# A change to a kernel

A Trainium2 kernel in Tile. Each change is traced through the code before it is run; then its result is given, and at the end why.

## The inputs

From the reference program:

~~~python
kernel_name = 'mk_seq_postln_d1_jaxref_r4_c9e7ab'
_drawn_inputs = setup_inputs
def setup_inputs(seed: int=0):
    np.random.seed(seed)
    _w = jnp.asarray
    def _L0_attn_setup():
        import jax, jax.numpy as jnp
        import numpy as np
        B, T, D_MODEL, D_STATE = (8, 512, 256, 64)
        key = jax.random.key(seed)
        ks = jax.random.split(key, 11)
        def lecun(k, shape):
            fan_in = shape[0]
            return jax.random.normal(k, shape, jnp.float32) / jnp.sqrt(jnp.float32(fan_in))
        return {'x': jax.random.normal(ks[0], (B, T, D_MODEL), jnp.float32), 'W_in': lecun(ks[1], (D_MODEL, D_STATE)), 'b_in': jnp.zeros((D_STATE,), jnp.float32), 'W_gate': lecun(ks[2], (D_MODEL, D_MODEL)), 'b_gate': jnp.zeros((D_MODEL,), jnp.float32), 'A': lecun(ks[3], (D_STATE, D_STATE)), 'Bm': lecun(ks[4], (D_STATE, D_STATE)), 'C': lecun(ks[5], (D_MODEL, D_STATE)), 'D': lecun(ks[6], (D_MODEL, D_STATE)), 'W_out': lecun(ks[7], (D_MODEL, D_MODEL)), 'b_out': jnp.zeros((D_MODEL,), jnp.float32)}
    _L0_attn_in = _L0_attn_setup()
    def _L0_ffn_setup():
        import jax, jax.numpy as jnp
        import numpy as np
        def _binarize(w):
            alpha = jax.lax.stop_gradient(jnp.mean(jnp.abs(w), axis=1, keepdims=True))
            bw = alpha * jnp.sign(w)
            return w + jax.lax.stop_gradient(bw - w)
        key = jax.random.key(seed)
        k1, k2, k3, k4, k5 = jax.random.split(key, 5)
        D, H = (256, 1024)
        x = jax.random.normal(k1, (64, 196, D), dtype=jnp.float32)
        w1 = jax.random.normal(k2, (H, D), dtype=jnp.float32) * 0.02
        b1 = jax.random.normal(k3, (H,), dtype=jnp.float32) * 0.02
        w2 = jax.random.normal(k4, (D, H), dtype=jnp.float32) * 0.02
        b2 = jax.random.normal(k5, (D,), dtype=jnp.float32) * 0.02
        return {'x': x, 'w1': w1, 'b1': b1, 'w2': w2, 'b2': b2}
    _L0_ffn_in = _L0_ffn_setup()
    _d = {'L0_attn_x': _L0_attn_in['x'], 'L0_attn_W_in': _L0_attn_in['W_in'], 'L0_attn_b_in': _L0_attn_in['b_in'], 'L0_attn_W_gate': _L0_attn_in['W_gate'], 'L0_attn_b_gate': _L0_attn_in['b_gate'], 'L0_attn_A': _L0_attn_in['A'], 'L0_attn_Bm': _L0_attn_in['Bm'], 'L0_attn_C': _L0_attn_in['C'], 'L0_attn_D': _L0_attn_in['D'], 'L0_attn_W_out': _L0_attn_in['W_out'], 'L0_attn_b_out': _L0_attn_in['b_out'], 'L0_ffn_w1': _L0_ffn_in['w1'], 'L0_ffn_b1': _L0_ffn_in['b1'], 'L0_ffn_w2': _L0_ffn_in['w2'], 'L0_ffn_b2': _L0_ffn_in['b2']}
    _x0 = _d['L0_attn_x']
    _d['L0_attn_x'] = jax.random.normal(jax.random.fold_in(jax.random.key(seed), 1), (2, 4096, 256), dtype=_x0.dtype)
    del _x0
    return _d
def setup_inputs(seed=0):
    import zlib
    import numpy as np
    out = dict(_drawn_inputs(seed))
    spreads = {'L0_attn_b_in': (0.0, 0.52), 'L0_attn_b_gate': (0.0, 0.727), 'L0_attn_b_out': (0.0, 0.1)}
    factors = {'L0_ffn_b1': 8.0, 'L0_ffn_b2': 2.923}
    for name, (base, spread) in spreads.items():
        noise = np.random.default_rng([zlib.crc32(name.encode()), seed]).standard_normal(out[name].shape)
        drawn = base * np.exp(spread * noise) if base else spread * noise
        out[name] = jnp.asarray(drawn.astype(out[name].dtype))
    for name, factor in factors.items():
        out[name] = (out[name] * factor).astype(out[name].dtype)
    return out
~~~

## The kernel

This version passes the check below.

~~~python
from contextlib import ExitStack
import concourse.bass as bass
import concourse.tile as tile
from concourse import mybir
from concourse._compat import with_exitstack
from concourse.masks import make_identity
FP = mybir.dt.float32
FR = mybir.dt.float32r
I32 = mybir.dt.int32
AF = mybir.ActivationFunctionType
ALU = mybir.AluOpType
AX = mybir.AxisListType
PSUM = bass.MemoryType.PSUM
P = 128
B, T, DM, S, H = 2, 4096, 256, 64, 1024
KD = DM // P
KH = H // P
SEG = 64
L = T // SEG
WARM = 48
N = 512
W = B * SEG
SPC = N // W
NC = L // SPC
TB = N // P
EPS = 1e-5
TOL = 2.0**-20
TGB = 9
XTB = 8
EARLY = 500
TOP, LOW = slice(0, S), slice(S, P)
@with_exitstack
def gated_recurrence_then_binary_ffn(
    ctx: ExitStack,
    tc: tile.TileContext,
    x: bass.AP,
    xT: bass.AP,
    W_in_AB: bass.AP,
    biases: bass.AP,
    W_gate: bass.AP,
    CD: bass.AP,
    W_out: bass.AP,
    b_out: bass.AP,
    w1: bass.AP,
    w1T: bass.AP,
    w2T: bass.AP,
    b2: bass.AP,
    out: bass.AP,
):
    nc = tc.nc
    cp = ctx.enter_context(tc.tile_pool(name="const", bufs=1))
    xp = ctx.enter_context(tc.tile_pool(name="xin", bufs=2))
    wk = ctx.enter_context(tc.tile_pool(name="work", bufs=2))
    sm = ctx.enter_context(tc.tile_pool(name="small", bufs=4))
    p_s = ctx.enter_context(tc.tile_pool(name="p_s", bufs=1, space=PSUM))
    p_m = ctx.enter_context(tc.tile_pool(name="p_m", bufs=1, space=PSUM))
    p_1 = ctx.enter_context(tc.tile_pool(name="p_1", bufs=3, space=PSUM))
    p_2 = ctx.enter_context(tc.tile_pool(name="p_2", bufs=1, space=PSUM))
    st = cp.tile([P, L + 1, B, SEG], FP, name="st")
    h_of, u_of = st[TOP], st[LOW]
    wab = cp.tile([P, KD * S + P], FP, name="wab")
    w_in = [wab[:, bass.ts(k, S)] for k in range(KD)]
    ab = wab[:, KD * S :]
    cd = cp.tile([P, DM], FP, name="cd")
    w_gate = cp.tile([P, KD, DM], FP, name="w_gate")
    w_out = cp.tile([P, KD, DM], FP, name="w_out")
    sg1 = cp.tile([P, KD, H], FR, name="sg1")
    sg2 = cp.tile([P, KH, DM], FR, name="sg2")
    bias_c = cp.tile([P, 1 + KD + KH], FP, name="bias_c")
    bin_c = bias_c[:, 0:1]
    b1_c = bias_c[:, 1 + KD :]
    bg_c = cp.tile([P, KD], FP, name="bg_c")
    al1 = cp.tile([P, KH], FP, name="al1")
    al2 = wk.tile([P, 2, DM], FP, tag="hlo", name="al2", bufs=3)
    bo_r = cp.tile([P, DM], FP, name="bo_r")
    b2_r = cp.tile([P, DM], FP, name="b2_r")
    al2_r = cp.tile([P, DM], FP, name="al2_r")
    ident = cp.tile([P, P], FP, name="ident")
    ones = cp.tile([P, P], FP, name="ones")
    neg_half = cp.tile([P, TB], FP, name="neg_half")
    cnt = cp.tile([P, 2], FP, name="cnt")
    flag = cp.tile([1, 1], I32, name="flag")
    flag_f = cp.tile([1, 1], FP, name="flag_f")
    x_tiles = {}
    def load_xT(c, pieces=1):
        x_tiles[c] = xp.tile([P, KD, N], FP, tag="xt", name=f"xt{c}", bufs=XTB)
        for k in range(pieces):
            cut = slice(k * KD // pieces, (k + 1) * KD // pieces)
            nc.sync.dma_start(out=x_tiles[c][:, cut, :], in_=xT[c][:, cut, :])
    FIRST = (L - WARM) // SPC
    nc.gpsimd.memset(ones, 1.0)
    nc.gpsimd.memset(ab[:, S:], 0.0)
    nc.scalar.dma_start(out=wab[:, : KD * S + S], in_=W_in_AB)
    load_xT(FIRST, KD)
    nc.scalar.dma_start(out=bias_c, in_=biases)
    nc.sync.dma_start(out=w_gate, in_=W_gate)
    nc.gpsimd.memset(h_of[:, L - WARM, :, :], 0.0)
    nc.gpsimd.memset(h_of[:, 0, :, 0:1], 0.0)
    nc.gpsimd.memset(cnt, 0.0)
    nc.gpsimd.memset(neg_half, -0.5)
    make_identity(nc, ident)
    nc.scalar.activation(flag_f, neg_half[0:1, 0:1], AF.Gelu)
    nc.vector.tensor_scalar(bg_c, bias_c[:, 1 : 1 + KD], 0.5, None, ALU.mult)
    def u_of_chunks(*chunks):
        n = N * len(chunks) // 2
        parts = [(chunks[0], 0), (chunks[1], 0) if len(chunks) == 2 else (chunks[0], 1)]
        ps = p_1.tile([P, N], FP, tag="h", name=f"ps_u{chunks[0]}")
        for k in range(KD):
            for (c, i), r in zip(parts, (LOW, TOP)):
                nc.tensor.matmul(
                    ps[r, :n],
                    w_in[k],
                    x_tiles[c][:, k, bass.ts(i, n)],
                    start=k == 0,
                    stop=k == KD - 1,
                    skip_group_check=True,
                )
        for (c, i), r in zip(parts, (LOW, TOP)):
            to = u_of[:, bass.ds(c * SPC + i * n // W, n // W)].rearrange("p j b k -> p (j b k)")
            if r is TOP and c == FIRST:
                nc.scalar.activation(to, ps[r, :n], AF.Identity, bias=bin_c[r, :])
            else:
                nc.vector.tensor_scalar(to, ps[r, :n], bin_c[r, :], None, ALU.add)
        have_u.update(chunks)
        yield
    p_h = p_s.tile([P, W], FP, name="ps_s")
    def idle_products(n):
        for _ in range(n):
            nc.tensor.matmul(p_h, ones, ones, start=True, stop=True)
    def steps(j):
        nc.tensor.matmul(p_h, ab, st[:, j].rearrange("p b k -> p (b k)"), start=True, stop=True)
        nc.scalar.activation(h_of[:, j + 1].rearrange("p b k -> p (b k)"), p_h[TOP, :], AF.Tanh)
    def first_states():
        nc.scalar.copy(h_of[:, 0, :, 1:SEG], h_of[:, L, :, 0 : SEG - 1])
    def compare():
        d = cp.tile([S, B, SEG - 1], FP, name="d")
        nc.vector.tensor_sub(d, h_of[:, L, :, 0 : SEG - 1], h_of[:, 0, :, 1:SEG])
        yield
        nc.vector.tensor_mul(d, d, d)
        yield
        nc.vector.tensor_scalar(d, d, TOL * TOL, None, ALU.is_le)
        yield
        nc.vector.tensor_reduce(cnt[TOP, 0:1], d, AX.XY, ALU.add)
        yield
    def count():
        ps = p_1.tile([P, N], FP, tag="h", name="ps_cnt")
        nc.tensor.matmul(ps[0:1, 0:1], ones[:, 0:1], cnt[:, 0:1], start=True, stop=True)
        nc.vector.tensor_copy(flag, ps[0:1, 0:1])
    def load_weights():
        nc.sync.dma_start(out=cd, in_=CD)
        nc.sync.dma_start(out=w_out, in_=W_out)
        nc.sync.dma_start(out=bo_r, in_=b_out.partition_broadcast(P))
        nc.sync.dma_start(out=b2_r, in_=b2.partition_broadcast(P))
    def halve_weights():
        nc.vector.tensor_scalar(w_out, w_out, 0.5, None, ALU.mult)
        nc.vector.tensor_scalar(bo_r, bo_r, 0.5, None, ALU.mult)
    def signs(dst, src, nm):
        for i in range(2):
            neg = wk.tile([P, N], FP, tag="xlo", name=f"neg{nm}_{i}")
            nc.vector.tensor_scalar(neg, src[:, bass.ts(i, N)], 0.0, None, ALU.is_lt)
            nc.vector.scalar_tensor_tensor(
                dst[:, bass.ts(i, N)], src[:, bass.ts(i, N)], 0.0, neg, ALU.is_gt, ALU.subtract
            )
    w_tiles = {}
    def load_w(n):
        half = bass.ts(n % 2, KH // 2)
        if n < 2:
            t = wk.tile([P, H], FP, tag="h", name=f"w1t{n}")
            nc.sync.dma_start(out=t, in_=w1T[:, n, :])
            t2 = wk.tile([P, KH // 2, DM], FP, tag="xhi", name=f"w1n{n}")
            nc.sync.dma_start(out=t2, in_=w1[:, half, :])
            w_tiles[n] = t, t2
        else:
            t = wk.tile([P, KH // 2, DM], FP, tag="h", name=f"w2t{n}")
            nc.sync.dma_start(out=t, in_=w2T[:, half, :])
            w_tiles[n] = t, None
    def prepare_w(n):
        half = bass.ts(n % 2, KH // 2)
        t, t2 = w_tiles[n]
        if n < 2:
            nc.vector.tensor_reduce(al1[:, half], t2, AX.X, ALU.add, apply_absolute_value=True)
            nc.vector.tensor_scalar(al1[:, half], al1[:, half], 1.0 / DM, None, ALU.mult)
            signs(sg1[:, n, :], t, f"a{n}")
        else:
            nc.vector.tensor_reduce(
                al2[:, n % 2, :],
                t.rearrange("p j d -> p d j"),
                AX.X,
                ALU.add,
                apply_absolute_value=True,
            )
            if n == 3:
                nc.vector.tensor_add(al2[:, 0, :], al2[:, 0, :], al2[:, 1, :])
            signs(
                sg2[:, half, :].rearrange("p j d -> p (j d)"),
                t.rearrange("p j d -> p (j d)"),
                f"b{n}",
            )
    def mean_w2():
        ps = p_1.tile([P, N], FP, tag="h", name="ps_al2")
        nc.tensor.matmul(ps[:, :DM], ones, al2[:, 0, :], start=True, stop=True)
        nc.vector.tensor_scalar(al2_r, ps[:, :DM], 1.0 / H, None, ALU.mult)
        yield
    class Stats:
        def __init__(self, r, name):
            self.r, self.name = r, name
            self.bs = sm.tile([P, TB, 6], FP, tag="bs", name=f"bs_{name}")
            self.mv = sm.tile([P, TB, 2], FP, tag="mv", name=f"mv_{name}")
            self.rs = sm.tile([P, TB], FP, tag="rs", name=f"rs_{name}")
        def gather(self, blocks):
            for i in blocks:
                nc.vector.bn_stats(self.bs[:, i, :], self.r[:, i, :])
        def merge(self, blocks):
            for i in blocks:
                nc.vector.bn_aggr(self.mv[:, i, :], self.bs[:, i, :])
        def root(self, blocks):
            cut = slice(blocks[0], blocks[-1] + 1)
            rs = self.rs[:, cut]
            nc.vector.tensor_scalar(rs, self.mv[:, cut, 1], EPS, None, ALU.add)
            nc.gpsimd.tensor_tensor(rs, rs, neg_half[:, cut], ALU.pow)
        def shift(self, blocks):
            cut = slice(blocks[0], blocks[-1] + 1)
            self.sh = sm.tile([P, TB], FP, tag="nm", name=f"nm_{self.name}_{blocks[0]}")
            nc.vector.scalar_tensor_tensor(
                self.sh[:, cut], self.mv[:, cut, 0], -1.0, self.rs[:, cut], ALU.mult, ALU.mult
            )
        def apply(self, blocks, engine):
            for i in blocks:
                r, rs = self.r[:, i, :], self.rs[:, i : i + 1]
                if engine is nc.scalar:
                    nc.scalar.activation(r, r, AF.Identity, bias=self.sh[:, i : i + 1], scale=rs)
                else:
                    nc.vector.tensor_scalar(r, r, self.mv[:, i, 0:1], rs, ALU.subtract, ALU.mult)
    def all_stats(r, name):
        st = Stats(r, name)
        for what in (st.gather, st.merge, st.root):
            what(range(TB))
        return st
    waiting = None
    def later(what, *args):
        if waiting is None:
            what(*args)
        else:
            waiting.append((what, args))
            if len(waiting) > 1:
                what, args = waiting.pop(0)
                what(*args)
    def gates(chunks, size, x_of=lambda c: x_tiles[c.c]):
        room = size
        for c in chunks:
            xt_ = x_of(c)
            c.t = wk.tile([P, KD, N], FP, tag="tg", name=f"tg{c.nm}", bufs=TGB)
            for m in range(KD):
                ps = p_1.tile([P, N], FP, tag="h", name=f"ps_g{c.nm}_{m}")
                for k in range(KD):
                    i = 0
                    while i < TB:
                        n = min(room, TB - i)
                        cut = bass.ds(i * P, n * P)
                        nc.tensor.matmul(
                            ps[:, cut],
                            w_gate[:, k, bass.ts(m, P)],
                            xt_[:, k, cut],
                            start=k == 0 and i == 0,
                            stop=k == KD - 1,
                            skip_group_check=True,
                        )
                        i += n
                        room -= n
                        if k == KD - 1 and i == TB:
                            later(c.tanh, m, ps)
                        if room == 0:
                            room = size
                            yield
    class Chunk:
        def __init__(self, c, name, at=lambda a, c: a[c]):
            self.c, self.nm, self.at, self.xt = c, name, at, None
            self.far = False
        def load_x(self):
            self.xt = xp.tile([P, KD, N], FP, tag="xt", name=f"xt_{self.nm}", bufs=XTB)
            nc.sync.dma_start(out=self.xt, in_=self.at(xT, self.c))
        def load_gate_x(self):
            load_xT(self.c)
        def load(self):
            c, nm = self.c, self.nm
            self.hu = xp.tile([P, N], FP, tag="hu", name=f"hu{nm}", bufs=3)
            for r, src in (
                (TOP, h_of[:, bass.ds(c * SPC + 1, SPC)]),
                (LOW, u_of[:, bass.ds(c * SPC, SPC)]),
            ):
                nc.sync.dma_start(out=self.hu[r, :], in_=src.rearrange("p j b k -> p (j b k)"))
        def load_n(self):
            c, nm = self.c, self.nm
            self.xn = xp.tile([P, TB, DM], FP, tag="xn", name=f"xn{nm}", bufs=4)
            nc.sync.dma_start(out=self.xn, in_=self.at(x, c))
        def add_row(self, r, row):
            for i in range(TB):
                nc.gpsimd.tensor_tensor(r[:, i, :], r[:, i, :], row, ALU.add)
        def gate(self):
            yield from gates([self], TB, lambda c: c.xt)
        def tanh(self, m, ps):
            nc.scalar.activation(
                self.t[:, m, :], ps, AF.Tanh, bias=bg_c[:, m : m + 1], scale=0.5
            )
        def mix(self):
            nm, xt_ = self.nm, self.xt
            ps = p_m.tile([P, KD, N], FP, tag="m", name=f"ps_y{nm}")
            for m in range(KD):
                nc.tensor.matmul(
                    ps[:, m, :], cd[:, bass.ts(m, P)], self.hu, start=True, stop=True
                )
                if m < KD - 1:
                    yield
            self.add_row(self.xn, bo_r)
            self.d = wk.tile([P, KD, N], FP, tag="o", name=f"d{nm}", bufs=1)
            nc.vector.tensor_sub(self.d, ps, xt_)
            yield
        def mix_end(self):
            d = self.d
            nc.vector.scalar_tensor_tensor(d, self.t, 1.0, d, ALU.add, ALU.mult)
            yield
            y = self.y = self.t
            nc.vector.scalar_tensor_tensor(y, self.xt, 2.0, d, ALU.mult, ALU.add)
            yield
        def project(self, half, pool=p_m, tag="m"):
            nm = self.nm
            if half == 0:
                self.ps_z = pool.tile([P, TB, DM], FP, tag=tag, name=f"ps_z{nm}")
            last = (half + 1) * TB // 2 - 1
            for i in range(half * TB // 2, last + 1):
                for k in range(KD):
                    nc.tensor.matmul(
                        self.ps_z[:, i, :],
                        self.y[:, k, bass.ts(i, P)],
                        w_out[:, k, :],
                        start=k == 0,
                        stop=k == KD - 1,
                    )
                if i < last:
                    yield
            if half == 1:
                x1 = self.x1 = self.xn
                nc.vector.scalar_tensor_tensor(x1, self.xn, 2.0, self.ps_z, ALU.mult, ALU.add)
                self.st1 = all_stats(x1, f"a{nm}")
            yield
        def shift(self):
            self.st1.shift(range(TB))
            yield
        def norm(self, engine=nc.scalar):
            self.st1.apply(range(TB), engine)
            yield
        def turn(self, apart=False):
            nm = self.nm
            ps = p_m.tile([P, KD, N], FP, tag="m", name=f"ps_t{nm}")
            for k in range(KD):
                for i in range(TB):
                    nc.tensor.transpose(
                        ps[:, k, bass.ts(i, P)], self.x1[:, i, bass.ts(k, P)], ident
                    )
            self.hi = wk.tile([P, KD, N], FR, tag="xhi", name=f"xhi{nm}")
            self.lo = wk.tile([P, KD, N], FR, tag="xlo", name=f"xlo{nm}")
            cuts = [slice(k, k + 1) for k in range(KD)] if apart else [slice(0, KD)]
            for k in cuts:
                nc.scalar.copy(self.hi[:, k, :], ps[:, k, :])
            for k in cuts:
                nc.vector.tensor_sub(self.lo[:, k, :], ps[:, k, :], self.hi[:, k, :].bitcast(FP))
            self.h = {}
            yield
        def blocks(self):
            nm, Q = self.nm, P // 32
            xb = wk.tile([P, DM // 32, TB, 32], FP, tag="xb", name=f"xb{nm}", bufs=1)
            nc.vector.transpose(
                out=xb, in_=self.x1.rearrange("p i (b r) -> p b i r", r=32)
            )
            self.lo = wk.tile([P, KD, N], FR, tag="xlo", name=f"xlo{nm}")
            for a in range(Q):
                for q in range(Q):
                    nc.sync.dma_start(
                        out=self.lo.bitcast(FP)[bass.ts(q, 32), :, bass.ts(a, P)],
                        in_=xb[bass.ts(a, 32), q :: Q, :, :].rearrange("p k i c -> p k (i c)"),
                    )
            yield
        def split(self):
            self.hi = wk.tile([P, KD, N], FR, tag="xhi", name=f"xhi{self.nm}")
            nc.scalar.copy(self.hi, self.lo.bitcast(FP))
            nc.vector.tensor_sub(self.lo, self.lo.bitcast(FP), self.hi.bitcast(FP))
            self.h = {}
            self.far = True
        def rest(self):
            self.add_row(self.x1, b2_r)
            yield
        def up(self, g, apart=False, between=None):
            nm = f"{self.nm}_{g}"
            h = wk.tile([P, 2, N], FP, tag="h", name=f"h{nm}")
            hi = wk.tile([P, 2, N], FR, tag="hhi", name=f"hhi{nm}", bufs=3)
            self.h[g] = h, hi
            for i in range(2):
                j = 2 * g + i
                ps = p_1.tile([P, N], FP, tag="h", name=f"ps_h{nm}_{i}")
                for n, (k, part) in enumerate((k, p) for p in (self.hi, self.lo) for k in range(KD)):
                    nc.tensor.matmul(
                        ps,
                        sg1[:, k, bass.ts(j, P)],
                        part[:, k, :],
                        start=n == 0,
                        stop=n == 2 * KD - 1,
                    )
                to = h[:, i, :]
                if self.far:
                    to = to.rearrange("p (i a c) -> p a i c", a=P // 32, c=32)
                nc.scalar.activation(
                    to,
                    ps.rearrange("p (a i c) -> p a i c", a=P // 32, c=32) if self.far else ps,
                    AF.Gelu,
                    bias=b1_c[:, j : j + 1],
                    scale=al1[:, j : j + 1],
                )
                if i == 0 and between is not None:
                    between()
                if i == 1:
                    for part in range(2) if apart else [slice(0, 2)]:
                        nc.scalar.copy(hi[:, part, :], h[:, part, :])
                yield
        def low(self, g, apart=False):
            h, hi = self.h[g]
            lo = wk.tile([P, 2, N], FR, tag="hlo", name=f"hlo{self.nm}_{g}", bufs=3)
            for i in range(2) if apart else [slice(0, 2)]:
                nc.vector.tensor_sub(lo[:, i, :], h[:, i, :], hi[:, i, :].bitcast(FP))
            self.h[g] = hi, lo
            yield
        def down_tiles(self, apart=False):
            nm = self.nm
            self.ps_o = p_2.tile([P, TB, DM], FP, tag="o", name=f"ps_o{nm}")
            self.banks = [(self.ps_o, tb, tb % 2 == 0) for tb in range(TB)]
            if apart:
                other = p_m.tile([P, TB, DM], FP, tag="m", name=f"ps_p{nm}")
                self.banks = [((self.ps_o, other)[tb % 2], tb // 2 * 2, True) for tb in range(TB)]
        def down_part(self, j, tb):
            ps, i, first = self.banks[tb]
            for part in self.h[j // 2]:
                nc.tensor.matmul(
                    ps[:, i, :],
                    part[:, j % 2, bass.ts(tb, P)],
                    sg2[:, j, :],
                    start=j == 0 and part is self.h[j // 2][0] and first,
                    stop=j == KH - 1 and part is self.h[j // 2][1],
                    skip_group_check=True,
                )
        def scale(self, blocks=range(TB)):
            cut = slice(blocks[0], blocks[-1] + 1)
            if blocks[0] == 0:
                self.o = wk.tile([P, TB, DM], FP, tag="o", name=f"o{self.nm}", bufs=1)
            ps, i, _ = self.banks[blocks[0]]
            row = al2_r.unsqueeze(1).to_broadcast([P, len(blocks), DM])
            nc.vector.tensor_tensor(
                self.o[:, cut, :], ps[:, i : i + len(blocks), :], row, ALU.mult
            )
        def add(self, blocks=range(TB), engine=nc.vector):
            cut = slice(blocks[0], blocks[-1] + 1)
            engine.tensor_tensor(
                self.x1[:, cut, :], self.x1[:, cut, :], self.o[:, cut, :], ALU.add
            )
            yield
        def stats(self):
            self.st2 = all_stats(self.x1, f"b{self.nm}")
            yield
        def store(self, blocks=range(TB), engine=nc.vector, queue=nc.sync):
            cut = slice(blocks[0], blocks[-1] + 1)
            if engine is nc.scalar:
                self.st2.shift(blocks)
            self.st2.apply(blocks, engine)
            queue.dma_start(
                out=self.at(out, self.c)[:, cut, :], in_=self.x1[:, cut, :]
            )
            yield
        def down(self, g, apart=False):
            if g == 0:
                self.down_tiles(apart)
            for i in range(2):
                for tb in range(TB):
                    self.down_part(2 * g + i, tb)
                if i == 0:
                    yield
            if g == KH // 2 - 1:
                self.scale()
            yield
        def down_end(self):
            st2 = self.st2 = Stats(self.x1, f"b{self.nm}")
            def products(tb):
                for j in range(KH // 2, KH):
                    self.down_part(j, tb)
                self.scale(range(tb, tb + 1))
            def add(tb):
                for _ in self.add(range(tb, tb + 1), nc.gpsimd if tb < TB - 1 else nc.vector):
                    pass
            def store(tb, engine):
                cut = slice(tb, tb + 1)
                st2.apply([tb], engine)
                queue = nc.scalar if tb % 2 else nc.sync
                queue.dma_start(out=self.at(out, self.c)[:, cut, :], in_=self.x1[:, cut, :])
            for tb in range(2):
                products(tb)
                add(tb)
            st2.gather([0])
            products(2)
            add(2)
            st2.gather([1])
            st2.merge([0, 1])
            st2.root([0, 1])
            products(3)
            add(3)
            st2.shift([0, 1])
            store(0, nc.scalar)
            store(1, nc.scalar)
            st2.gather([2, 3])
            st2.merge([2, 3])
            st2.root([2, 3])
            store(2, nc.vector)
            store(3, nc.vector)
            yield
        def redo(self):
            self.load_x()
            self.load()
            self.load_n()
            pieces = [self.gate, self.mix, self.mix_end, lambda: self.project(0), lambda: self.project(1)]
            pieces += [self.shift, self.norm, self.turn, self.rest]
            for g in range(KH // 2):
                pieces += [lambda g=g, f=f: f(g) for f in (self.up, self.low, self.down)]
            for piece in pieces + [self.add, self.stats, self.store]:
                for _ in piece():
                    pass
    ch = [Chunk(c, f"{c}") for c in range(NC)]
    COST = {"u": 2000, "gate": 860, "part": 640, "mix": 860, "project": 860, "turn": 860, "up": 860, "down": 860}
    plan = [*range(L - WARM, L), *range(L)]
    done = 0
    since = 0
    have_u = set()
    def ready():
        return done < len(plan) and plan[done] // SPC in have_u
    def next_steps():
        nonlocal done
        steps(plan[done])
        done += 1
        if done == WARM:
            first_states()
        for i in range(3):
            if done == WARM + (i + 1) * SPC:
                ch[i].load()
        for what, args in waiting or ():
            what(*args)
        if waiting:
            waiting.clear()
    def emit(what, pieces, pace=5600):
        nonlocal since
        for _ in pieces:
            since += COST.get(what, 0)
            if since >= pace:
                since = min(since - pace, pace // 2)
                if ready():
                    next_steps()
    def step():
        if ready():
            next_steps()
    def do(i, what, *args, pace=5600):
        if not 0 <= i < len(ch):
            return
        if what == "load":
            need = WARM + (ch[i].c + 1) * SPC
            while done < need:
                next_steps()
            ch[i].load()
        elif what in ("load_n", "load_x", "load_gate_x"):
            getattr(ch[i], what)()
        else:
            emit(what, getattr(ch[i], what)(*args), pace)
    early = gates([ch[i] for i in (4, 5, 6, 7, 0, 1, 2, 3, 8, 9)], 3)
    def parts(n, pace):
        emit("part", (next(early, None) for _ in range(n)), pace)
    ET = mybir.EngineType
    with tc.manual_schedule(engines={ET.PE, ET.Activation, ET.DVE, ET.Pool, ET.SP}):
        waiting = []
        for c in range(FIRST + 1, FIRST + 6):
            load_xT(c)
        idle_products(7)
        emit("u", u_of_chunks(FIRST), 1 << 30)
        since = 0
        pairs = [(5, 6), (7, 8), (9, 10), (11, 12), (13, 14), (), (1, 2)]
        loads = [[10, 11], [12, 13], [14, 15, 0], [1, 2], [3], [], []]
        for n, pair in enumerate(pairs):
            before = 2 if n == 0 else 1
            parts(before, EARLY)
            if pair:
                emit("", u_of_chunks(*pair))
                if pair == (13, 14):
                    emit("", u_of_chunks(15, 0))
                emit("u", [None], EARLY)
            for c in loads[n]:
                load_xT(c)
            if n == 0:
                load_weights()
            if n == 3:
                halve_weights()
            if n >= 5:
                load_xT(n + 3)
                for i in ((0,), (1, 2))[n - 5]:
                    ch[i].load_n()
            for i in range(7 - before):
                if 1 <= n < 5 and i == 0:
                    load_w(n - 1)
                if 2 <= n < 6 and i == 3:
                    prepare_w(n - 2)
                parts(1 if (n, i) != (6, 5) else 0, EARLY)
        assert done >= WARM + SPC, done
        emit("u", u_of_chunks(3), EARLY)
        for i in range(4):
            ch[i].xt = x_tiles[i]
        do(0, "mix", pace=850)
        do(0, "mix_end")
        parts(1, 600)
        assert done >= WARM + 2 * SPC, done
        do(1, "mix", pace=850)
        do(1, "mix_end")
        parts(1, 600)
        do(0, "project", 0, p_2, "o", pace=1700)
        do(0, "project", 1, pace=1700)
        assert done >= WARM + 3 * SPC, done
        do(2, "mix", pace=1700)
        do(0, "shift")
        do(1, "project", 0, p_2, "o", pace=1700)
        do(0, "norm")
        do(1, "project", 1, pace=1700)
        mixed = ch[2].mix_end()
        next(mixed)
        parts(2, 1700)
        while waiting:
            next_steps()
        waiting = None
        do(0, "turn", True)
        emit("", mean_w2())
        do(1, "norm", nc.vector)
        do(0, "rest")
        next(mixed)
        parts(2, 1700)
        for i in (4, 5):
            do(i, "load_x")
        end = len(ch) - 1
        parts_met = compare()
        since = -1 << 40
        late = gates(ch[10:], TB)
        for c in range(end):
            far = 0 < c < end - 1
            if c > 0:
                do(c + 1, "shift")
                do(c + 1, "norm")
                do(c - 1, "low", 3)
                if far:
                    do(c + 1, "blocks")
            do(c, "up", 0)
            step()
            do(c - 1, "down", 2)
            if c > 0:
                do(c + 2, "mix")
                do(c + 2, "mix_end")
            do(c, "low", 0)
            do(c + 3, "load")
            do(c + 6, "load_x")
            if c % 2 == 0:
                do(10 + c // 2, "load_gate_x")
            do(c, "up", 1)
            step()
            do(c - 1, "down", 3)
            def add():
                do(c - 1, "add", range(TB), nc.gpsimd if c == end - 1 else nc.vector)
                if c < end - 1:
                    do(c - 1, "stats")
            if 1 <= c <= 12:
                add()
                emit("gate", (next(late, None) for _ in range(KD)))
            if not far:
                do(c + 1, "turn")
            do(c, "low", 1)
            if not 1 <= c <= 12:
                add()
            do(c + 1, "rest")
            do(c, "up", 2)
            if c < end - 1:
                do(c - 1, "store", range(TB), nc.scalar)
                do(c + 3, "load_n")
            do(c, "low", 2)
            if c == end - 1:
                do(c - 1, "stats")
            if c == end - 2:
                assert done == len(plan), done
                next(parts_met)
                next(parts_met)
            step()
            do(c, "down", 0)
            do(c + 2, "project", 0)
            do(c + 2, "project", 1)
            do(c, "up", 3, False, ch[c + 1].split if far else None)
            step()
            do(c, "down", 1)
            if c == end - 1:
                do(c - 1, "store")
            if c == end - 2:
                next(parts_met)
                next(parts_met)
        count()
        do(end, "up", 0)
        do(end - 1, "low", 3)
        do(end, "low", 0)
        do(end - 1, "down", 2)
        do(end - 1, "down", 3)
        do(end, "up", 1)
        do(end - 1, "add")
        do(end - 1, "stats")
        do(end, "low", 1)
        do(end, "up", 2)
        do(end, "low", 2)
        do(end, "down", 0, True)
        do(end, "up", 3, True)
        do(end - 1, "store", range(TB), nc.scalar)
        do(end, "low", 3, True)
        do(end, "down", 1)
        do(end, "down_end")
    hs = cp.tile([P, L + 1 + 7, B], FP, name="hs")
    met = nc.values_load(flag, min_val=0, max_val=B * S * (SEG - 1))
    with tc.If(met < B * S * (SEG - 1)):
        nc.vector.memset(hs[TOP, L, :], 0.0)
        with tc.For_i(0, SEG, 1) as k:
            nc.vector.tensor_copy(hs[TOP, 0, :], hs[TOP, L, :])
            nc.vector.tensor_copy(hs[LOW, 0:L, :].unsqueeze(3), u_of[:, 0:L, :, bass.ds(k, 1)])
            for j in range(L):
                nc.tensor.matmul(p_h[:, 0:B], ab, hs[:, j, :], start=True, stop=True)
                nc.scalar.activation(hs[TOP, j + 1, :], p_h[TOP, 0:B], AF.Tanh)
            nc.vector.tensor_copy(
                h_of[:, 1 : L + 1, :, bass.ds(k, 1)], hs[TOP, 1 : L + 1, :].unsqueeze(3)
            )
        with tc.For_i(0, NC, 1) as c:
            Chunk(c, "s", lambda a, c: a[bass.ds(c, 1)].squeeze(0)).redo()
def kernel(**inputs):
    import numpy as np
    import concourse.bacc as bacc
    from concourse.bass_utils import run_bass_kernel_spmd
    v = {k.removeprefix("L0_"): np.asarray(a) for k, a in inputs.items()}
    rows = lambda a, n: np.ascontiguousarray(a.reshape(n, P, -1).transpose(1, 0, 2))
    xs = v["attn_x"].reshape(B, SEG, L, DM).transpose(2, 0, 1, 3)
    arrays = {
        "x": xs.reshape(NC, TB, P, DM).transpose(0, 2, 1, 3),
        "xT": xs.reshape(NC, N, KD, P).transpose(0, 3, 2, 1),
        "W_in_AB": np.concatenate(
            [*v["attn_W_in"].reshape(KD, P, S), np.concatenate([v["attn_A"], v["attn_Bm"]], 0)], 1
        ),
        "biases": np.concatenate(
            [
                np.concatenate([v["attn_b_in"]] * 2).reshape(P, 1),
                v["attn_b_gate"].reshape(KD, P).T,
                v["ffn_b1"].reshape(KH, P).T,
            ],
            1,
        ),
        "W_gate": rows(v["attn_W_gate"], KD),
        "CD": np.concatenate([v["attn_C"].T, v["attn_D"].T], 0),
        "W_out": rows(v["attn_W_out"], KD),
        "b_out": v["attn_b_out"],
        "w1": rows(v["ffn_w1"], KH),
        "w1T": rows(v["ffn_w1"].T, KD),
        "w2T": rows(v["ffn_w2"].T, KH),
        "b2": v["ffn_b2"],
    }
    arrays = {f"in_{k}": np.ascontiguousarray(a) for k, a in arrays.items()}
    nc = bacc.Bacc("TRN2", target_bir_lowering=False, num_devices=1)
    args = [
        nc.dram_tensor(k, a.shape, mybir.dt.from_np(a.dtype), kind="ExternalInput").ap()
        for k, a in arrays.items()
    ]
    args.append(nc.dram_tensor("out_y", (NC, P, TB, DM), FP, kind="ExternalOutput").ap())
    with tile.TileContext(nc) as tc:
        gated_recurrence_then_binary_ffn(tc, *args)
    r = run_bass_kernel_spmd(nc, [arrays], core_ids=[0])
    y = r.results[0]["out_y"].transpose(0, 2, 1, 3).reshape(L, B, SEG, DM)
    return np.ascontiguousarray(y.transpose(1, 2, 0, 3).reshape(B, T, DM))
~~~

## The check

Each version is built for the chip and then run in the instruction-level simulator with its race detector on. The run must end, and the outputs must be finite and agree with the reference within bounds. A version can fail by a data race, a semaphore race, a deadlock, NaN or inf, wrong values, a read of memory that it has not written, or a refusal by the build. The simulator fills memory that was never written with NaN and refuses most reads of bytes that still belong to an earlier tile. Tile gives a tile its slot at its first write; tiles of one tag take their slots in the order in which the code first writes them, while other ready work may be reordered; a deadlock over slots is found when the kernel is built. The race detector takes semaphore waits and drains, with what follows from them, as order. Queue order serves between TensorE's matmuls and transposes, except in the row-tile case below; on another engine it does not order a compute instruction's write after an earlier compute instruction's read, whatever the distance. It also counts as data races, when nothing orders them, two engines on one PSUM bank and 32-partition quadrant, reads included; two matmuls from different row tiles of one tiling mode into one bank and quadrant; and two Pool instructions in which different Q7 cores both read or both write the same 16 partitions, the cores being counted from each operand's start partition. A wait on an engine's compute instruction covers its earlier compute instructions. Most reads of SBUF or PSUM bytes last written under another tensor's name are refused, padding included.

## Change 1, to the kernel above

~~~diff
--- before.py
+++ after.py
@@ -281,14 +281,13 @@
             nc.sync.dma_start(out=self.xt, in_=self.at(xT, self.c))
         def load_gate_x(self):
             load_xT(self.c)
-        def load(self):
-            c, nm = self.c, self.nm
-            self.hu = xp.tile([P, N], FP, tag="hu", name=f"hu{nm}", bufs=3)
-            for r, src in (
-                (TOP, h_of[:, bass.ds(c * SPC + 1, SPC)]),
-                (LOW, u_of[:, bass.ds(c * SPC, SPC)]),
-            ):
-                nc.sync.dma_start(out=self.hu[r, :], in_=src.rearrange("p j b k -> p (j b k)"))
+        def load_u(self):
+            self.hu = xp.tile([P, N], FP, tag="hu", name=f"hu{self.nm}", bufs=3)
+            src = u_of[:, bass.ds(self.c * SPC, SPC)]
+            nc.sync.dma_start(out=self.hu[LOW, :], in_=src.rearrange("p j b k -> p (j b k)"))
+        def load_h(self):
+            src = h_of[:, bass.ds(self.c * SPC + 1, SPC)]
+            nc.sync.dma_start(out=self.hu[TOP, :], in_=src.rearrange("p j b k -> p (j b k)"))
         def load_n(self):
             c, nm = self.c, self.nm
             self.xn = xp.tile([P, TB, DM], FP, tag="xn", name=f"xn{nm}", bufs=4)
@@ -341,7 +340,9 @@
             if half == 1:
                 x1 = self.x1 = self.xn
                 nc.vector.scalar_tensor_tensor(x1, self.xn, 2.0, self.ps_z, ALU.mult, ALU.add)
-                self.st1 = all_stats(x1, f"a{nm}")
+            yield
+        def stats1(self):
+            self.st1 = all_stats(self.x1, f"a{self.nm}")
             yield
         def shift(self):
             self.st1.shift(range(TB))
@@ -380,16 +381,19 @@
                         in_=xb[bass.ts(a, 32), q :: Q, :, :].rearrange("p k i c -> p k (i c)"),
                     )
             yield
-        def split(self):
+        def split_hi(self):
             self.hi = wk.tile([P, KD, N], FR, tag="xhi", name=f"xhi{self.nm}")
             nc.scalar.copy(self.hi, self.lo.bitcast(FP))
+            yield
+        def split_lo(self):
             nc.vector.tensor_sub(self.lo, self.lo.bitcast(FP), self.hi.bitcast(FP))
             self.h = {}
             self.far = True
+            yield
         def rest(self):
             self.add_row(self.x1, b2_r)
             yield
-        def up(self, g, apart=False, between=None):
+        def up(self, g, apart=False):
             nm = f"{self.nm}_{g}"
             h = wk.tile([P, 2, N], FP, tag="h", name=f"h{nm}")
             hi = wk.tile([P, 2, N], FR, tag="hhi", name=f"hhi{nm}", bufs=3)
@@ -415,8 +419,6 @@
                     bias=b1_c[:, j : j + 1],
                     scale=al1[:, j : j + 1],
                 )
-                if i == 0 and between is not None:
-                    between()
                 if i == 1:
                     for part in range(2) if apart else [slice(0, 2)]:
                         nc.scalar.copy(hi[:, part, :], h[:, part, :])
@@ -520,9 +522,11 @@
             yield
         def redo(self):
             self.load_x()
-            self.load()
+            self.load_u()
+            self.load_h()
             self.load_n()
             pieces = [self.gate, self.mix, self.mix_end, lambda: self.project(0), lambda: self.project(1)]
+            pieces += [self.stats1]
             pieces += [self.shift, self.norm, self.turn, self.rest]
             for g in range(KH // 2):
                 pieces += [lambda g=g, f=f: f(g) for f in (self.up, self.low, self.down)]
@@ -545,7 +549,7 @@
             first_states()
         for i in range(3):
             if done == WARM + (i + 1) * SPC:
-                ch[i].load()
+                ch[i].load_h()
         for what, args in waiting or ():
             what(*args)
         if waiting:
@@ -568,7 +572,8 @@
             need = WARM + (ch[i].c + 1) * SPC
             while done < need:
                 next_steps()
-            ch[i].load()
+            ch[i].load_u()
+            ch[i].load_h()
         elif what in ("load_n", "load_x", "load_gate_x"):
             getattr(ch[i], what)()
         else:
@@ -604,6 +609,7 @@
                 load_xT(n + 3)
                 for i in ((0,), (1, 2))[n - 5]:
                     ch[i].load_n()
+                    ch[i].load_u()
             for i in range(7 - before):
                 if 1 <= n < 5 and i == 0:
                     load_w(n - 1)
@@ -616,22 +622,24 @@
             ch[i].xt = x_tiles[i]
         do(0, "mix", pace=850)
         do(0, "mix_end")
-        parts(1, 600)
+        parts(2, 600)
         assert done >= WARM + 2 * SPC, done
         do(1, "mix", pace=850)
         do(1, "mix_end")
         parts(1, 600)
         do(0, "project", 0, p_2, "o", pace=1700)
         do(0, "project", 1, pace=1700)
+        do(0, "stats1")
         assert done >= WARM + 3 * SPC, done
         do(2, "mix", pace=1700)
         do(0, "shift")
         do(1, "project", 0, p_2, "o", pace=1700)
         do(0, "norm")
         do(1, "project", 1, pace=1700)
+        do(1, "stats1")
         mixed = ch[2].mix_end()
         next(mixed)
-        parts(2, 1700)
+        parts(1, 1700)
         while waiting:
             next_steps()
         waiting = None
@@ -658,10 +666,16 @@
             do(c, "up", 0)
             step()
             do(c - 1, "down", 2)
+            if c == end - 2:
+                do(c, "low", 0)
             if c > 0:
                 do(c + 2, "mix")
                 do(c + 2, "mix_end")
-            do(c, "low", 0)
+            if c != end - 2:
+                do(c, "low", 0)
+            if c == end - 1:
+                next(parts_met)
+                next(parts_met)
             do(c + 3, "load")
             do(c + 6, "load_x")
             if c % 2 == 0:
@@ -679,32 +693,35 @@
             if not far:
                 do(c + 1, "turn")
             do(c, "low", 1)
+            if c == end - 1:
+                next(parts_met)
+                next(parts_met)
             if not 1 <= c <= 12:
                 add()
             do(c + 1, "rest")
             do(c, "up", 2)
+            if far:
+                do(c + 1, "split_hi")
+            do(c, "low", 2)
             if c < end - 1:
                 do(c - 1, "store", range(TB), nc.scalar)
                 do(c + 3, "load_n")
-            do(c, "low", 2)
             if c == end - 1:
                 do(c - 1, "stats")
             if c == end - 2:
                 assert done == len(plan), done
-                next(parts_met)
-                next(parts_met)
             step()
             do(c, "down", 0)
             do(c + 2, "project", 0)
             do(c + 2, "project", 1)
-            do(c, "up", 3, False, ch[c + 1].split if far else None)
+            if far:
+                do(c + 1, "split_lo")
+            do(c + 2, "stats1")
+            do(c, "up", 3)
             step()
             do(c, "down", 1)
             if c == end - 1:
                 do(c - 1, "store")
-            if c == end - 2:
-                next(parts_met)
-                next(parts_met)
         count()
         do(end, "up", 0)
         do(end - 1, "low", 3)
~~~

### Trace

1. The diff by hunk.
 - `load` splits into `load_u` (allocates tag `hu`, bufs=3, fills `LOW`) and `load_h` (fills `TOP`).
 - `project(1)` loses `all_stats`, which moves to `stats1`.
 - `split` becomes `split_hi` (ACT, tag `xhi`) and `split_lo` (DVE, in place on `lo`), both generators; `up` loses `between`.
 - `redo` follows the new names.
 - `next_steps` calls `load_h` only; `do(.., "load")` calls both.
 - The n=5 and n=6 passes gain `ch[i].load_u()`.
 - `parts` counts go from 1,1,2 to 2,1,1.
 - In the main loop `low` 0 moves for c=13, `compare` moves to c=14, `split_hi` and `low` 2 come before `store`, and `split_lo` and `stats1` follow `project`.

2. Does any `load_h` run before its `self.hu` exists? SPC=512/128=4, WARM=48, FIRST=4. At pace 500 each part (640) and each u (2000) triggers one step. Pass n=0 gives 2+1+5=8. Passes 1 to 4 give 8 each, so 40. Pass 5 has no pair, giving 47. In pass 6 the leading part gives 48 and the u gives 49. Then `load_u` runs for chunks 1 and 2, and five parts bring 54. `ch[0].load_h` fires at done=52, after its `load_u` in pass 5. Chunk 1 fires at 56 and chunk 2 at 60, both after pass 6. Every tile exists.

3. Who writes the bytes that `load_u` reads? Chunk 0's u comes from `u_of_chunks(15, 0)` in pass 4. Chunks 1 and 2 come from `u_of_chunks(1, 2)` in pass 6, emitted before the loads in that pass. The DVE writes precede the SP reads and Tile places the waits. `hu` has three slots for chunks 0, 1, 2; chunk 3 loads at c=0, after mixes 0 to 2 are emitted. Both halves are written before `mix` multiplies `self.hu`: chunk 1's `load_h` at step 56 precedes `do(1, "mix")`, and chunk 2's at 60 precedes `do(2, "mix")`.

4. Step counts in the moved stretch. `u_of_chunks(3)` gives 55, with `since` at 250. Mix 0 (860 each, pace 850) gives 56, 57. `parts(2, 600)` gives 58, 59, leaving 300. The assert for 56 holds. Mix 1 gives 60, 61; `parts(1, 600)` gives 62, leaving 300. Project 0 goes 1160, 2020 (step 63, left 320), 1180, 2040 (step 64, left 340). The assert for 60 holds.

5. Does the earlier part block on the `tg` slots? TGB=9 and the early list has ten chunks; the tenth is chunk 9, with blocks 144 to 159 counted from 0. Its m=0 ends at block 151, in the 51st part (blocks 150 to 152). The passes consume 42+6=48 parts, so parts 49 and 50 follow mix 0 and part 51 now follows mix 1, before `do(0, "project", 0, ...)`. The nine slots hold 4,5,6,7,0,1,2,3,8. The tanh for chunk 9 is emitted in step 62, after that step's own tanh. It must wait until chunk 0's `t`, which is `self.y`, is released by `project(1)`. This is a real new wait at the head of ACT's queue.

6. Does that wait close a cycle? `manual_schedule` lists Activation, so ScalarE, strict FIFO by the Trainium skill's TensorE page, issues in code order and tanh 63 sits behind the gate tanh. PE order is: project i=0, i=1, matmul 63, i=2, i=3, matmul 64. Matmul 63 needs tanh 62, which is ahead of the blocked instruction. Project i=2 and i=3 need `y`, `w_out` and the `p_2` tile; `y` comes from DVE `mix_end`, whose gate tanhs were emitted long before. Matmul 64, which needs tanh 63, is emitted at the second yield of `project(1)`, after i=3. So slot 0 frees before anything on PE needs tanh 63. The chain is open, though with a margin of one step. Earlier slot waits of this kind exist across engines too: the DMA for x chunk 13 is emitted in pass 1 while x 5 still has gate reads to come.

7. PSUM in that stretch. `p_1` has three slots. Part 51 also starts `ps_g9_1` (block 152) while `ps_g9_0` waits for its tanh. `ps_g8_1` was read by the tanh flushed with part 48, and `ps_u3` by DVE. Two of three are live, and no other `p_1` tile is requested before part 54. This closes.

8. The `while waiting` drain. Nothing is pending there now: the m=0 tanh flushed at step 62 and m=1 ends at block 159, part 54, after `waiting = None`, so `later` calls it directly. Steps: mix 2 gives 65, project 1 gives 66 and 67, part 52 none (1040), the last two parts 68. Inside the loop, `load` at c forces done to 64+4c, so at c=12 done reaches 112, and the c=13 assert `done == len(plan)` holds with 48+64=112.

9. Statistics. Chunk 0: `stats1` precedes `shift`. Chunk 1: `stats1` precedes `norm(nc.vector)` and the c=0 code. Chunks from 2 on: `stats1` at c precedes `shift` at c+1. In `redo` it precedes `shift`. Tags `bs`, `mv`, `rs` keep their allocation order.

10. `split_hi` at c=1, 7, 13. It needs an `xhi` slot of two: chunk c holds one until `up` 3 and chunk c-1's last reader was its `up` 3 in the previous trip. It reads `lo` after 16 SP DMAs emitted at the top of the trip, which wait on a DVE transpose and an older ACT norm, so nothing ahead depends on ACT's later work. `split_lo` follows on DVE; the in-place write is elementwise on the same bytes, and Tile orders it after ACT's read. `far` and `h = {}` are set before chunk c+1's `up` 0. At c=14 `far` is false and `turn` serves chunk 15.

11. `low` 2 before `store`: the `hlo` slots (three) hold (c,0), (c,1), with (c-1,3) used by `down` 3 already emitted. `h` slots for `up` 3 need only `low` 1. `store` still precedes `load_n(c+3)`, which needs chunk c-1's `xn` among four. At c=13 `low` 0 before `mix` frees and takes nothing new.

12. `compare` yields four times; four `next` calls remain, two and two at c=14, with h at L complete since c=12. `count()` runs after the loop, so `cnt` is final. `do(end, "up", 3, True)` still matches the shortened signature.

13. Weighing: no access loses its writer or its order. The riskiest change is the chunk 9 tanh waiting for chunk 0's `tg` slot, which closes because matmul 64 is emitted after `project(1)`'s i=3 products. The forecast is a pass, with the small doubt on that narrow slot margin.

Verdict before the run: it passes the check (chance of passing: 85 in 100).

### Result

The version passed the check. It also gave the right result on a Trainium2 chip.

## Why change 1 passed

A near version deadlocked:

~~~text
DeadlockException: Deadlock detected!
Tile o12_3813 (needed by I-3814, InstTensorTensor from kernel.py::457) is waiting for a slot of tag 'o' of pool 'work' (bufs=1); all of that tag's slots are held by d15_3777.
Tile ps_o13_3862 (needed by I-3863, InstMatmult from kernel.py::443) is waiting for a slot of tag 'o' of pool 'p_2' (bufs=1); all of that tag's slots are held by ps_o12_3640.
If the tiles on a line above must be live at the same time, raise bufs= for their tag or give some of them another tag.
  line 796, in kernel: with tile.TileContext(nc) as tc:
~~~

From that version to this one:

~~~diff
--- before.py
+++ after.py
@@ -667,10 +667,11 @@
             step()
             do(c - 1, "down", 2)
+            if c == end - 2:
+                do(c, "low", 0)
             if c > 0:
                 do(c + 2, "mix")
-                mixed = ch[c + 2].mix_end() if c + 2 <= end else iter(())
-                for _ in range(1 if c == end - 2 else 2):
-                    next(mixed, None)
-            do(c, "low", 0)
+                do(c + 2, "mix_end")
+            if c != end - 2:
+                do(c, "low", 0)
             if c == end - 1:
                 next(parts_met)
@@ -683,6 +684,4 @@
             step()
             do(c - 1, "down", 3)
-            if c > 0:
-                next(mixed, None)
             def add():
                 do(c - 1, "add", range(TB), nc.gpsimd if c == end - 1 else nc.vector)
~~~

The fragile place is the single slot of tag `o` in pool `work` (`bufs=1`). `mix` writes `d` there, `mix_end` reads it last in the `scalar_tensor_tensor` that forms `y`, and `scale` writes `o` there from `down` 3.

With end=15 and c=13, the near version took only one piece of chunk 15's `mix_end` before `do(c - 1, "down", 3)`. Its second piece, the last reader of `d15`, came from `next(mixed, None)` after that call. The write of `o12` therefore came earlier in code order than the read that frees `d15`. The message names exactly this pair. Its second line follows: `ps_o12` is read by the same `scale` multiply, so `ps_o13` cannot get the one slot of `p_2`.

Here `do(c + 2, "mix_end")` runs both pieces before `down` 3, so `d15` ends before `o12` is written. `d15` itself gets the slot because chunk 11's `add`, the reader of `o11`, is emitted in trip 12. Moving `low` 0 ahead of `mix` at c=13 leaves this order intact. The rule comes from the stated Tile behaviour, from the code order that `manual_schedule` fixes on DVE, and from the message.

The trace in hindsight. The outcome was reached without examining tag `o`, the near version's failure. Steps 4 to 6 decided it: they recount correctly and close a different slot wait, chunk 9's tanh on tag `tg`.

Step 7 is false: "no other `p_1` tile is requested before part 54". `mean_w2` takes `ps_al2` from `p_1` after part 52 and before parts 53 and 54. It is harmless, since `ps_g9_0` has its tanh emitted by then.

Step 11 is false: "frees and takes nothing new". `low` 0 first writes `lo` in tag `hlo`, and makes the last read of its `h` tile. `down` 2 of chunk 12 is already emitted, so only `lo` of (12,3) and (13,0) share the three slots.

Step 8 is false where it says that `load` forces the count and that `done` reaches 112 at c=12. The loop starts at 68 and each trip calls `step()` four times, so `done` is 72+4c at the end of trip c and reaches 112 at the end of trip 10; `load`'s bound of 64+4c never forces a step. Step 12's "since c=12" is late for the same reason. Both are harmless, since the recurrence only ends earlier.

The pass settles step 13's doubt about the `tg` margin.

To carry over. When pieces of a generator are moved around other calls in a Tile kernel's `manual_schedule` region, check for each `bufs=1` tag that the old tile's last read is emitted before the next tile's first write, including tiles of another name such as `d` and `o`.
